# A change to a kernel

A Trainium2 kernel in raw Bass. Each change is traced through the code before it is run; then its result is given, and at the end why.

## The inputs

The reference program's inputs, by name, type and shape:

~~~text
x: float32 [32, 64, 128]
ctx_1024: float32 [32, 1601, 128]
mask_BxS2_bk0: bool [32, 1601]
L0_xattn_ln_x_g: float32 [128]
L0_xattn_ln_x_b: float32 [128]
L0_xattn_ln_l_g: float32 [128]
L0_xattn_ln_l_b: float32 [128]
L0_xattn_Wq: float32 [128, 1024]
L0_xattn_Wkv: float32 [128, 2048]
L0_xattn_Wout: float32 [1024, 128]
L0_xattn_ln_o_g: float32 [128]
L0_xattn_ln_o_b: float32 [128]
L0_attn_Wq: float32 [128, 128]
L0_attn_bq: float32 [128]
L0_attn_Wk: float32 [128, 128]
L0_attn_bk: float32 [128]
L0_attn_Wv: float32 [128, 128]
L0_attn_bv: float32 [128]
L0_attn_Wo: float32 [128, 128]
L0_attn_bo: float32 [128]
L0_attn_slopes: float32 [16]
L0_ffn_clip_x: float32 [1]
L0_ffn_clip_down: float32 [1]
L0_ffn_w_gate: float32 [352, 128]
L0_ffn_w_up: float32 [352, 128]
L0_ffn_w_down: float32 [128, 352]
~~~

## The kernel

This version passes the check below. Parts that the changes do not touch are left out, as marked.

~~~python
from contextlib import ExitStack
import numpy as np
import concourse.bass as bass
from concourse import mybir
F32 = mybir.dt.float32
F16 = mybir.dt.float16
BF16 = mybir.dt.bfloat16
U8 = mybir.dt.uint8
I32 = mybir.dt.int32
ALU = mybir.AluOpType
ACT = mybir.ActivationFunctionType
AX = mybir.AxisListType
B, M, N, D, H, E = 32, 64, 1601, 128, 16, 64
HQ = H * M
PAIRS = B // 2
P = 128
HALF = HQ // 2
LAG = 2
RING = 4
SRING = 2
EPS = 1e-5
AH, AE = 16, 8
FF = 352
FC = [(0, 128), (128, 128), (256, 96)]
TOK = B * M
# ... lines 26 to 29 left out
class Plan:
    def __init__(self, first, at):
# ... lines 32 to 34 left out
        self.CH = self.FULL + 1
        self.TILES = self.CH + 1
# ... lines 37 to 42 left out
        self.STEPS = len(self.steps)
        self.GROUPS = -(-self.CH // 4)
        self.PARTS = self.KEYS // 512 + 1
        self.JOB_T, self.JOB_Q = 0, self.GROUPS
        self.JOB_MAX = self.JOB_Q + 4
# ... lines 48 to 54 stand in the diff
    def chunk(self, tile):
        return self.CH - 1 if tile == 1 else tile - 2
    def jobs_at(self, t):
        steps = self.at["T"] + self.at["Q"] + self.at["MAX"] + [self.at["MT"]]
# ... lines 59 to 76 stand in the diff
    es = ExitStack()
    with es:
        sb = lambda name, shape, dt: es.enter_context(nc.sbuf_tensor(name, shape, dt))
        def happened(value):
            return not isinstance(value, int) or value > 0
# ... lines 82 to 127 left out
        s_kexp_ready = es.enter_context(nc.semaphore("kexp_ready"))
        s_lat_loaded = [es.enter_context(nc.semaphore(f"lat_loaded{k}")) for k in range(2)]
        s_lat_moments = es.enter_context(nc.semaphore("lat_moments"))
        s_lat_rstd = es.enter_context(nc.semaphore("lat_rstd"))
        s_lat_stored = es.enter_context(nc.semaphore("lat_stored"))
        s_lat_ve = es.enter_context(nc.semaphore("lat_ve"))
        s_lhat_ready = es.enter_context(nc.semaphore("lhat_ready"))
        s_lnT_ready = es.enter_context(nc.semaphore("lnT_ready"))
        s_lt_ready = es.enter_context(nc.semaphore("lt_ready"))
        s_mask32_ready = es.enter_context(nc.semaphore("mask32_ready"))
        s_mask_col = es.enter_context(nc.semaphore("mask_col"))
        s_maskbias_ready = es.enter_context(nc.semaphore("maskbias_ready"))
# ... lines 140 to 145 left out
        s_rstd_a = es.enter_context(nc.semaphore("rstd_a"))
        s_rstd_b = es.enter_context(nc.semaphore("rstd_b"))
# ... lines 148 to 156 stand in the diff
        s_raw_zero = es.enter_context(nc.semaphore("raw_zero"))
        s_rden_ready = es.enter_context(nc.semaphore("rden_ready"))
# ... lines 159 to 161 left out
        s_attn_b = es.enter_context(nc.semaphore("attn_b"))
        s_self_scores = es.enter_context(nc.semaphore("self_scores"))
# ... lines 164 to 180 left out
        s_values_done = es.enter_context(nc.semaphore("values_done"))
        s_vblk_ready = es.enter_context(nc.semaphore("vblk_ready"))
        s_x1_ready = es.enter_context(nc.semaphore("x1_ready"))
        s_x2_ready = es.enter_context(nc.semaphore("x2_ready"))
# ... lines 185 to 187 left out
        s_xhat_ready = es.enter_context(nc.semaphore("xhat_ready"))
        s_xmax_row = es.enter_context(nc.semaphore("xmax_row"))
        s_xmax_one = es.enter_context(nc.semaphore("xmax_one"))
# ... lines 191 to 208 stand in the diff
        qkc_l = sb("qkc_l", [P, 2, HQ], F16)
        qkl_h = sb("qkl_h", [P, HQ], F16)
        qkl_l = sb("qkl_l", [P, HQ], F16)
        mrow = sb("mrow", [1, HQ], F16)
        mT = sb("mT", [8, P], F16)
        mx = sb("mx", [P, 8, 4], F32)
# ... lines 215 to 225 stand in the diff
        rstd = sb("rstd", [P, WHOLE.CH], F32)
        a_h = sb("a_h", [P, 2, H, D], F16)
        a_l = sb("a_l", [P, 2, H, D], F16)
# ... lines 229 to 235 left out
        def words(at, *shape):
            n = int(np.prod(shape))
            v = arena[:, at:at + n]
            if len(shape) == 2:
                v = v.rearrange("p (a b) -> p a b", a=shape[0])
            if len(shape) == 3:
                v = v.rearrange("p (a b c) -> p a b c", a=shape[0], b=shape[1])
            return v
# ... lines 244 to 247 left out
        lat = words(11264, PAIRS, D)
        lt_hi = words(13312, 1024).bitcast(F16).rearrange("p (a b) -> p a b", a=PAIRS)
        lt_lo = words(8704, 1024).bitcast(F16).rearrange("p (a b) -> p a b", a=PAIRS)
# ... lines 251 to 256 left out
        diag = words(11872, D)
        lnT_all = x2_all[:, :, :].rearrange("p a b -> p (a b)").bitcast(F16).rearrange("p (a b) -> p a b", a=2)
        ltT_all = xf_all[:, :, :].rearrange("p a b -> p (a b)").bitcast(F16).rearrange("p (a b) -> p a b", a=2)
        z_c = [words(0, 2, HQ), words(2048, 2, HQ)]
# ... lines 261 to 267 stand in the diff
        xq32 = words(6144, 2048)
        hq = words(8192, 3072).bitcast(BF16).rearrange("p (a b) -> p a b", a=3)
        xq = words(11264, 1024).bitcast(BF16).rearrange("p (a b) -> p a b", a=PAIRS)
        xqT = words(12288, 1024).bitcast(BF16)
# ... lines 272 to 282 left out
        rows = {k: sb(f"row_{k}", [P, D], F32) for k in ("go", "bo", "abo", "abv")}
        cols = {k: sb(f"col_{k}", [P, 1], F32) for k in ("gx", "bx", "gl", "bl", "bq", "bk")}
        slope_row = sb("slope_row", [P, AH], F32)
        clip_row = sb("clip_row", [P, 2], F32)
# ... lines 287 to 292 stand in the diff
        early = sb("early", [P, 2], F32)
        early_flag = sb("early_flag", [P, 1], I32)
# ... lines 295 to 316 left out
        qT = sb("qT", [P, D], F32)
        kT = sb("kT", [P, D], F32)
# ... lines 319 to 327 left out
        bank = [es.enter_context(nc.psum_tensor(f"bank{k}", [P, 512], F32)) for k in range(8)]
        ubank, sbank, jbank, abank = bank[0:2], bank[2:4], bank[4:6], bank[6:8]
        SETUP = ([("wq", 0), ("wq", 1), ("early", 0)] + [("wk", k) for k in range(4)] + [("A", k) for k in range(8)]
# ... lines 331 to 345 left out
            cl, hg = divmod(k, 4)
            return t[:, cl, 8 * (hg // 2) + hg % 2:8 * (hg // 2) + 8:2, :]
# ... lines 348 to 360 stand in the diff
            for back in range(2):
                if since > back:
                    tail(plan, i - 1 - back, (j + 1 + back) % 2, s + back * 2 * plan.STEPS)
        def drain_pairs(plan, tail):
            for s in range(4 * plan.STEPS):
                if s < 2 * plan.STEPS:
                    tail(plan, PAIRS - 1, 1, s)
                    tail(plan, PAIRS - 2, 0, s + 2 * plan.STEPS)
                else:
                    tail(plan, PAIRS - 1, 1, s)
        block = es.enter_context(nc.Block())
        @block.sync
        def _(sp):
            def load_ctx(plan, b, par):
                mid = plan.FIRST + plan.FULL * P
                sp.dma_start(raw[:, par, 0:plan.FULL, :], ctx[bass.ds(b, 1), plan.FIRST:mid, :].rearrange("o (p c) d -> (o p) c d", c=plan.FULL)).then_inc(s_ctx_loaded[par], 16)
                for half in range(2 if plan.PAIRED else 1):
                    sp.dma_start(raw[M * half:M * half + plan.TAIL, par, plan.FULL, :], ctx[bass.ds(b, 1), mid:N, :].rearrange("o p d -> (o p) d")).then_inc(s_ctx_loaded[par], 16)
            def load_queries(n):
                sp.dma_start(lnT[:, :, :], lnT_dram[:, :, bass.ds(n * M, M)].rearrange("s d q -> d s q")).then_inc(s_lnT_loaded, 16)
            def load_latents(n, par):
# ... lines 382 to 388 stand in the diff
                sp.wait_ge(s_jobs_taken, n * plan.JOBS + plan.JOBS)
                sp.dma_start(mrow[0:1, :], mT[:, :]).then_inc(s_shift_loaded, 16)
# ... lines 391 to 398 left out
            def rden_rows(b, par, pair):
# ... lines 400 to 405 left out
                for odd in range(2):
                    sp.dma_start(rdenb[E * odd:E * odd + E, :, M * par:M * par + M], row[odd].partition_broadcast(E)).then_inc(s_den_loaded, 16)
            def load_x(p):
                if happened(p):
                    sp.wait_ge(s_x1_ready, p)
                sp.dma_start(xpair[:, :], x[bass.ds(p * 2, 2), :, :].rearrange("b q d -> (b q) d")).then_inc(s_x_loaded, 16)
            sp.dma_start(lat, x.rearrange("(a b) q d -> (b q) a d", b=2)).then_inc(s_in_lat, 16)
# ... lines 413 to 415 left out
            for k, w in (("go", lno_g), ("bo", lno_b), ("abo", a_bo), ("abv", a_bv)):
                sp.dma_start(rows[k][:, :], w.partition_broadcast(P)).then_inc(s_in_rows, 16)
# ... lines 418 to 422 left out
            def attention(plan):
# ... lines 424 to 432 stand in the diff
                sp.dma_start(lnT_dram.rearrange("s d q -> d s q"), lnT_all).then_inc(s_lat_stored, 16)
# ... lines 434 to 440 stand in the diff
                sp.wait_ge(s_jobs_made, plan.JOB_Q + 4)
# ... lines 442 to 451 left out
                def body(i, j, since, last):
                    for k in range(2):
                        b, par = i * 2 + k, k
# ... lines 455 to 461 stand in the diff
                        if not last:
                            sp.wait_ge(s_values_done, b * plan.STEPS + plan.LAT)
# ... lines 464 to 494 left out
        def _(pool):
# ... lines 496 to 499 left out
            g.memset(ident[:, :], 0.0).then_inc(s_pool_c, 1)
            g.memset(ones[:, :], 1.0)
            g.memset(bmask_tmp[:, :], 1.0)
            g.memset(nhalf[:, :], -0.5).then_inc(s_pool_c, 1)
            pool.wait_ge(s_pool_c, 2)
            g.affine_select(out=ident[:, :], in_=ident[:, :], pattern=[[-1, P]], compare_op=ALU.not_equal,
                            fill=1.0, base=0, channel_multiplier=1).then_inc(s_ident, 1)
            g.affine_select(out=blockmask[:, :], in_=bmask_tmp[:, :], pattern=[[-AE, AH]], compare_op=ALU.is_ge,
                            fill=0.0, base=0, channel_multiplier=1).then_inc(s_pool_c, 1)
# ... lines 509 to 521 stand in the diff
                g.memset(mask_bias[plan][:, :, :], 0.0)
            g.memset(hmax[:, :], 0.0).then_inc(s_consts, 1)
            pool.wait_ge(s_consts, 1)
            for r in range(2):
                pool.wait_ge(s_lat_moments, r + 1)
                g.tensor_tensor(sve[:, :], smv[:, :, 1], epsrow[:, :], ALU.add).then_inc(s_lat_ve, 1)
                pool.wait_ge(s_lat_ve, r + 1)
                g.tensor_tensor(srs[:, :], sve[:, :], nhalf[:, :], ALU.pow).then_inc(s_lat_rstd, 1)
            masked, count = setup_done("mask", WHOLE)
            pool.wait_ge(masked, count)
            def ahead(plan, n, par, t):
                at, CH = plan.at, plan.CH
                if t == at["RSTD"]:
                    pool.wait_ge(s_ctx_moments, n + 1)
                    g.tensor_tensor(ve[:, 0:CH], mv[:, 0:CH, 1], epsrow[:, 0:CH], ALU.add).then_inc(s_ctx_ve, 1)
                    pool.wait_ge(s_ctx_ve, n + 1)
                    g.tensor_tensor(rstd[:, 0:CH], ve[:, 0:CH], nhalf[:, 0:CH], ALU.pow).then_inc(s_ctx_rstd, 1)
                if t == at["MASK"]:
                    pool.wait_ge(s_xhat_ready, n + 1)
# ... lines 541 to 560 stand in the diff
                    r = (at["P0"], at["P1"]).index(s)
                    pool.wait_ge(s_moments_a, p * 2 + r + 1)
# ... lines 563 to 575 stand in the diff
                if s == at["P2"]:
                    pool.wait_ge(s_moments_b, p + 1)
                    g.tensor_tensor(sve[:, 2:3], smv[:, 2:3, 1], epsrow[:, 0:1], ALU.add).then_inc(s_ve_b, 1)
                    pool.wait_ge(s_ve_b, p + 1)
                    g.tensor_tensor(srs[:, 2:3], sve[:, 2:3], nhalf[:, 0:1], ALU.pow).then_inc(s_rstd_b, 1)
            def attention(plan):
                for t in range(plan.STEPS):
                    ahead(plan, 0, 0, t)
                for t in range(plan.STEPS):
                    prep(plan, 0, 0, t)
                    ahead(plan, 1, 1, t)
# ... lines 587 to 593 stand in the diff
                            ahead(plan, i * 2 + k + 2, k, t)
                        background(plan, i, j, since, s, tail)
# ... lines 596 to 602 left out
                drain_pairs(plan, tail)
# ... lines 604 to 609 left out
        def _(act):
# ... lines 611 to 641 left out
            def prep(plan, n, par, t):
                for j in plan.jobs_at(t):
                    bk = jbank[j % 2]
                    if j < plan.JOB_Q:
                        m, width = j - plan.JOB_T, min(4, plan.CH - 4 * (j - plan.JOB_T)) * P
                        act.wait_ge(s_jobs_made, n * plan.JOBS + j + 1)
                        a.activation(xtT_h[:, par, 512 * m:512 * m + width], bk[:, 0:width], ACT.Copy).then_inc(s_xtT_hi, 1)
                    elif j < plan.JOB_MAX:
                        q = j - plan.JOB_Q
                        act.wait_ge(s_jobs_made, n * plan.JOBS + j + 1)
                        hf, cl = divmod(q, 2)
                        col = slice(HALF * hf, HALF * hf + HALF)
                        if q == 1 and happened(n):
                            act.wait_ge(s_scores_ready, (n - 1) * plan.STEPS + plan.LAT)
                        if cl == 0:
                            a.activation(qkc_h[:, par, col], bk[:, :], ACT.Identity, bias=ident[:, 127:128]).then_inc(s_qk_hi, 1)
                        else:
                            a.activation(qkl_h[:, col], bk[:, :], ACT.Copy).then_inc(s_qk_hi, 1)
            def probs(plan, i, k, t):
# ... lines 661 to 679 stand in the diff
            def copy_latents_part(plan, b, pair, k, j, h):
                act.wait_ge(s_values_done, b * plan.STEPS + min(h + 1, plan.LAT))
                if k == 0 and h == 0 and happened(pair - 1):
                    act.wait_ge(s_attn_a, (pair - 2) * 3 + 1)
                a.activation(z_l[j][:, k, HALF * h:HALF * h + HALF], ubank[h][:, :], ACT.Copy).then_inc(s_ul_copied, 1)
            def tail(plan, p, j, s):
                at = plan.at
                if s == at["XHT_OUT"]:
                    act.wait_ge(s_attn_a, p * 3 + 2)
                    a.activation(xhT[:, :], abank[0][:, 0:P], ACT.Copy).then_inc(s_xhT_ready, 1)
                if s == at["QKV_OUT"]:
                    act.wait_ge(s_attn_a, p * 3 + 3)
                    if happened(p):
                        act.wait_ge(s_self_scores, 2 * p)
                    a.activation(qT[:, :], abank[0][:, 0:P], ACT.Identity, bias=cols["bq"][:, :])
                    a.activation(kT[:, :], abank[0][:, P:2 * P], ACT.Identity, bias=cols["bk"][:, :]).then_inc(s_qk_ready, 1)
                if s == at["EXP"]:
                    act.wait_ge(s_tsc_shifted, p + 1)
                    flat = tsc[:, :, :].rearrange("p h k -> p (h k)")
                    a.activation(flat, flat, ACT.Exp).then_inc(s_sprobs_ready, 1)
                if s in at["PT_OUT"]:
                    m = at["PT_OUT"].index(s)
                    act.wait_ge(s_attn_b, p * 7 + 3 + m)
                    a.activation(pT[:, 4 * m:4 * m + 4, :].rearrange("p h q -> p (h q)"), abank[1][:, :], ACT.Copy).then_inc(s_pT_ready, 1)
                if s == at["CXT_OUT"]:
                    act.wait_ge(s_attn_b, p * 7 + 6)
                    a.activation(cxT[:, :], abank[1][:, 0:P], ACT.Copy).then_inc(s_cxT_ready, 1)
            def attention(plan):
# ... lines 708 to 710 left out
                def body(i, j, since, last):
                    for s in range(2 * plan.STEPS):
                        k, t = divmod(s, plan.STEPS)
                        b = i * 2 + k
                        more = not (last and k == 1)
# ... lines 716 to 722 stand in the diff
                            copy_context_part(plan, b - 1, i - 1 + k, 1 - k, (j + 1 + k) % 2, t - LAG + 2)
# ... lines 724 to 739 left out
                drain_pairs(plan, tail)
# ... lines 741 to 764 left out
        def _(pe):
            mm = nc.tensor.matmul
# ... lines 767 to 769 left out
            for q, (kind, k) in enumerate(SETUP):
                bk = setup_bank(kind, k)
                if q >= 8:
                    emptied, count = setup_done(*SETUP[q - 8])
# ... lines 774 to 806 left out
                if kind == "A":
                    cl, hg = divmod(k, 4)
                    formed, count = setup_done("wk", 3)
                    pe.wait_ge(formed, count)
                    for c in range(4):
                        h = head_of(hg, c)
                        rws = slice(E * (h % 2), E * (h % 2) + E)
# ... lines 814 to 840 left out
            def job(plan, n, par, j):
# ... lines 842 to 850 left out
                elif j < plan.JOB_MAX:
                    if j == plan.JOB_Q:
                        pe.wait_ge(s_lnT_loaded, 16 * n + 16)
                    hf, cl = divmod(j - plan.JOB_Q, 2)
# ... lines 855 to 859 left out
                elif j < plan.JOB_MT:
# ... lines 861 to 868 left out
                    else:
                        rest = plan.KEYS - 512 * part
# ... lines 871 to 879 left out
            def scores(plan, i, k, t):
# ... lines 881 to 889 left out
                parts = [(bk[r * hf:r * hf + r, :] if half is None else bk[0:r, :], slice(HALF * hf, HALF * hf + HALF))
# ... lines 891 to 902 left out
                if tile == 0:
                    for dst, col in parts:
                        op = mm(dst, onesrow[0:1, 0:r], mrow[0:1, col], start=False, stop=True)
                op.then_inc(s_scores_ready, 1)
# ... lines 907 to 930 stand in the diff
                if s in at["ST1"]:
                    q = at["ST1"].index(s)
# ... lines 933 to 939 stand in the diff
                        for cl, z in enumerate((z_c, z_l)):
                            for odd in range(2):
                                col = slice((2 * c + odd) * E, (2 * c + odd) * E + E)
# ... lines 943 to 952 left out
                if s == at["XHT"]:
                    pe.wait_ge(s_xh_ready, p + 1)
                    nc.tensor.transpose(abank[0][:, 0:P], xh[:, :], ident[:, :]).then_inc(s_attn_a, 1)
                if s == at["QKV"]:
                    pe.wait_ge(s_xhT_ready, p + 1)
                    mm(abank[0][:, 0:P], awT[:, 0, :], xhT[:, :], start=True, stop=True)
                    mm(abank[0][:, P:2 * P], awT[:, 1, :], xhT[:, :], start=True, stop=True)
                    for k in range(2):
# ... lines 961 to 977 stand in the diff
                    if m == 1:
# ... lines 979 to 982 left out
                    op.then_inc(s_attn_b, 1)
                if s == at["PV"]:
                    pe.wait_ge(s_pT_ready, 2 * p + 2)
                    pe.wait_ge(s_vblk_ready, p + 1)
# ... lines 987 to 989 left out
                    op.then_inc(s_attn_b, 1)
                if s == at["CXT"]:
                    pe.wait_ge(s_cx_ready, p + 1)
                    nc.tensor.transpose(abank[1][:, 0:P], cx[:, :], ident[:, :]).then_inc(s_attn_b, 1)
                if s == at["WO"]:
                    pe.wait_ge(s_cxT_ready, p + 1)
                    mm(abank[1][:, 0:P], cxT[:, :], awT[:, 3, :], start=True, stop=True).then_inc(s_attn_b, 1)
            def attention(plan):
# ... lines 998 to 1000 left out
                def body(i, j, since, last):
                    for s in range(2 * plan.STEPS):
                        k, t = divmod(s, plan.STEPS)
                        b = i * 2 + k
                        more = not (last and k == 1)
                        scores(plan, i, k, t)
                        if more:
                            prep(plan, b + 1, 1 - k, t)
                        if t >= LAG:
                            values(plan, b, k, t - LAG)
                        elif since or k == 1:
                            values(plan, b - 1, 1 - k, t - LAG + plan.STEPS)
# ... lines 1013 to 1022 left out
                body(PAIRS - 2, 0, 2, False)
                body(PAIRS - 1, 1, 2, True)
                for t in range(plan.STEPS - LAG, plan.STEPS):
                    values(plan, B - 1, 1, t)
                drain_pairs(plan, tail)
                pe.wait_ge(s_probs_ready, B * plan.STEPS)
            pe.wait_ge(s_early_ready, 1)
            with pe.If(pe.value_load(early_flag[0:1, 0:1], min_val=0, max_val=1) == 0):
                attention(WINDOW)
            with pe.Else():
                attention(WHOLE)
# ... lines 1034 to 1037 left out
            mm(bank[0][:, P:P + 1], ones[0:1, :], fst[0:1, 1:2], start=True, stop=True).then_inc(s_xmax_ready, 1)
# ... lines 1039 to 1043 left out
            pe.wait_ge(s_x2_ready, PAIRS)
# ... lines 1045 to 1067 left out
        def _(dve):
# ... lines 1069 to 1121 left out
            for kind, k in SETUP:
# ... lines 1123 to 1131 left out
                if kind == "mask":
                    dve.wait_ge(s_setup_made, setup_made(kind, k))
                    view = lambda r, c0, c1: bk[0:r, c0 * B:c1 * B].rearrange("p (c b) -> p b c", b=B)
                    tail = P if k.PAIRED else k.TAIL
# ... lines 1136 to 1183 left out
            def ahead(plan, n, par, t):
                at, CH = plan.at, plan.CH
# ... lines 1186 to 1202 left out
            def prep(plan, n, par, t):
                at, CH, JOBS = plan.at, plan.CH, plan.JOBS
                for j in plan.jobs_at(t):
# ... lines 1206 to 1211 left out
                    elif j < plan.JOB_MAX:
                        q = j - plan.JOB_Q
                        dve.wait_ge(s_qk_hi, 4 * n + q + 1)
                        hf, cl = divmod(q, 2)
                        col = slice(HALF * hf, HALF * hf + HALF)
                        if cl == 0:
                            v.scalar_tensor_tensor(qkc_l[:, par, col], bk[:, :], ident[:, 127:128], qkc_h[:, par, col], ALU.add, ALU.subtract).then_inc(s_jobs_taken, 1)
                        else:
                            v.tensor_tensor(qkl_l[:, col], bk[:, :], qkl_h[:, col], ALU.subtract).then_inc(s_jobs_taken, 1)
# ... lines 1221 to 1226 left out
                            v.tensor_reduce(negm[:, :], mx[:, :, 0:plan.PARTS], AX.X, ALU.max, negate=True).then_inc(s_negm_ready, 1)
                    else:
# ... lines 1229 to 1246 stand in the diff
                    if happened(b):
                        dve.wait_ge(s_den_stored, 16 * b)
                    v.tensor_tensor(rcol[:, :], dcol[:, 0, :], dcol[:, 1, :], ALU.add).then_inc(s_dsum_ready, 1)
# ... lines 1250 to 1257 left out
            def tail(plan, p, j, s):
# ... lines 1259 to 1268 left out
                if s == at["X1"]:
# ... lines 1270 to 1277 left out
                    v.tensor_tensor(x1[:, :], t1[:, :], xpair[:, :], ALU.add).then_inc(s_x1_ready, 1)
# ... lines 1279 to 1284 left out
                if s == at["VBLK"]:
                    v.tensor_tensor(x1b[:, :], x1[:, :], rows["abo"][:, :], ALU.add)
                    dve.wait_ge(s_qk_ready, p + 1)
                    for half in range(2):
                        rws = slice(64 * half, 64 * half + 64)
                        for k in range(2):
                            src = abank[0][rws, (2 + k) * P:(3 + k) * P].rearrange("p (a b e) -> p a b e", b=2, e=AE)[:, :, half, :]
                            bias = rows["abv"][rws, :].rearrange("p (a b e) -> p a b e", b=2, e=AE)[:, :, half, :]
                            op = v.tensor_tensor(vblk[rws, k, :, 9 * half:9 * half + AE], src, bias, ALU.add)
                    op.then_inc(s_vblk_ready, 1)
# ... lines 1295 to 1301 stand in the diff
                        v.tensor_reduce(smax[:, :], tsc[:, :, :], AX.X, ALU.max).then_inc(s_smax_ready, 1)
                if s == at["CX"]:
                    dve.wait_ge(s_attn_b, p * 7 + 5)
                    src = abank[1][:, 0:8 * 18].rearrange("p (a b e) -> p a b e", b=2, e=AE + 1)
                    v.reciprocal(sden[:, :, :].unsqueeze(3), src[:, :, :, AE:AE + 1]).then_inc(s_sden_ready, 1)
                    dve.wait_ge(s_sden_ready, p + 1)
                    v.tensor_tensor(cx[:, :].rearrange("p (a b e) -> p a b e", b=2, e=AE), src[:, :, :, 0:AE],
                                    sden[:, :, :].unsqueeze(3).to_broadcast([P, 8, 2, AE]), ALU.mult).then_inc(s_cx_ready, 1)
                if s == at["X2"]:
                    dve.wait_ge(s_attn_b, p * 7 + 7)
                    v.tensor_tensor(x2[:, :], abank[1][:, 0:D], x1b[:, :], ALU.add).then_inc(s_x2_ready, 1)
                    dve.wait_ge(s_x2_ready, p + 1)
                    moments(x2[:, :], 2).then_inc(s_moments_b, 1)
                if s == at["XF"]:
# ... lines 1316 to 1320 left out
                    v.tensor_reduce(amax[:, bass.ds(p, 1)], xf, AX.X, ALU.max, apply_absolute_value=True).then_inc(s_pair_done, 1)
            def attention(plan):
# ... lines 1323 to 1328 left out
                def body(i, j, since, last):
                    for s in range(2 * plan.STEPS):
                        k, t = divmod(s, plan.STEPS)
                        b = i * 2 + k
# ... lines 1333 to 1339 stand in the diff
                            ahead(plan, b + 2, k, t)
                        if k == 1:
# ... lines 1342 to 1422 left out
~~~

## The check

Each version is built for the chip and then run in the instruction-level simulator with its race detector on. The run must end, and the outputs must be finite and agree with the reference within bounds. A version can fail by a data race, a semaphore race, a deadlock, NaN or inf, wrong values, a read of memory that it has not written, or a refusal by the build. The simulator fills memory that was never written with NaN and refuses most reads of bytes that still belong to an earlier tile. The race detector takes semaphore waits and drains, with what follows from them, as order. Queue order serves between TensorE's matmuls and transposes, except in the row-tile case below; on another engine it does not order a compute instruction's write after an earlier compute instruction's read, whatever the distance. It also counts as data races, when nothing orders them, two engines on one PSUM bank and 32-partition quadrant, reads included; two matmuls from different row tiles of one tiling mode into one bank and quadrant; and two Pool instructions in which different Q7 cores both read or both write the same 16 partitions, the cores being counted from each operand's start partition. A wait on an engine's compute instruction covers its earlier compute instructions. Most reads of SBUF or PSUM bytes last written under another tensor's name are refused, padding included.

## Change 1, to the kernel above

~~~diff
--- before.py
+++ after.py
@@ -48,7 +48,6 @@
         self.JOB_MT = self.JOB_MAX + 8 * self.PARTS
         self.JOBS = self.JOB_MT + 1
         self.at = at
-        self.POOL_LO = [t for t in range(self.STEPS) if t not in at["DVE_LO"]]
     def rows(self, t):
         tile, half = self.steps[t]
         return P if half is None or tile > 1 else (M, self.TAIL)[tile]
@@ -59,18 +58,18 @@
         return [j for j, step in enumerate(steps) if step == t]
 WHOLE = Plan(0, dict(
     STATS={14: (0, 5), 15: (5, 9), 16: (9, 13)}, AGGR=17, RSTD=18, XHAT=20, MASK=21,
-    T=[0.5, 1.5, 2.5, 3.5], Q=[4.5, 5.5, 6.5, 7.5], XT=8, XLO={9: (0, 3), 10: (3, 6), 11: (6, 9), 12: (9, 11), 13: (11, 13)},
+    T=[0.5, 1.5, 2.5, 3.5], Q=[4.5, 5.5, 6.5, 7.5], XV={8: (0, 3), 9: (3, 6), 10: (6, 9), 11: (9, 11), 12: (11, 13)},
     MAX=[11 + m // 3 + 0.5 * (m % 3 > 0) for m in range(32)], MT=23,
-    DVE_LO=[4, 5, 6, 7], RDEN=8,
+    RDEN=8,
     ST1=[10, 11, 14, 15], YN=[13, 17], ST2=17, M0=19, P0=19, X1=21, M1=22, P1=23, XH=24, XHT=25, XHT_OUT=26, QKV=27, QKV_OUT=28,
-    VBLK=29, KEXP=[30, 31], SC=[34, 36], ALIBI=[35, 37], SHIFT=38, EXP=40, PT=[41, 43], PT_OUT=[42, 44],
+    VBLK=29, KEXP=30, SC=34, ALIBI=[35, 37], SHIFT=38, EXP=40, PT=[41, 43], PT_OUT=[42, 44],
     PV=45, CX=47, CXT=48, CXT_OUT=49, WO=50, X2=51, P2=51, XF=53))
 WINDOW = Plan(N - 448, dict(
     STATS={1: (0, 4)}, AGGR=1, RSTD=2, XHAT=6, MASK=6,
-    T=[0], Q=[0, 1, 1, 1.5], XT=2, XLO={3: (0, 4)}, MAX=[2, 2.5, 3, 3.5, 4, 4.5, 4.5, 5], MT=5.5,
-    DVE_LO=[], RDEN=3,
+    T=[0], Q=[0, 1, 1, 1.5], XV={2: (0, 4)}, MAX=[2, 2.5, 3, 3.5, 4, 4.5, 4.5, 5], MT=5.5,
+    RDEN=3,
     ST1=[3, 4, 7, 8], YN=[6, 9], ST2=9, M0=10, P0=10, X1=11, M1=11, P1=12, XH=13, XHT=14, XHT_OUT=14, QKV=15, QKV_OUT=15,
-    VBLK=16, KEXP=[16, 17], SC=[18, 21], ALIBI=[18, 22], SHIFT=22, EXP=23, PT=[24, 25], PT_OUT=[24, 25],
+    VBLK=16, KEXP=16, SC=18, ALIBI=[18, 19], SHIFT=20, EXP=22, PT=[24, 25], PT_OUT=[24, 25],
     PV=26, CX=27, CXT=28, CXT_OUT=28, WO=29, X2=30, P2=30, XF=31))
 def program(nc, x, ctx, mask, lnx_g, lnx_b, lnl_g, lnl_b, wq, wkv, wout, lno_g, lno_b,
             a_wq, a_bq, a_wk, a_bk, a_wv, a_bv, a_wo, a_bo, slopes, clip_x, clip_d, w_gate, w_up, w_down, out):
@@ -148,9 +147,6 @@
         s_ve_a = es.enter_context(nc.semaphore("ve_a"))
         s_ve_b = es.enter_context(nc.semaphore("ve_b"))
         s_pool_c = es.enter_context(nc.semaphore("pool_c"))
-        s_probs_hi_ready = es.enter_context(nc.semaphore("probs_hi_ready"))
-        s_probs_lo_dve = es.enter_context(nc.semaphore("probs_lo_dve"))
-        s_probs_lo_pool = es.enter_context(nc.semaphore("probs_lo_pool"))
         s_probs_ready = es.enter_context(nc.semaphore("probs_ready"))
         s_qk_hi = es.enter_context(nc.semaphore("qk_hi"))
         s_qk_ready = es.enter_context(nc.semaphore("qk_ready"))
@@ -191,18 +187,16 @@
         s_xmax_ready = es.enter_context(nc.semaphore("xmax_ready"))
         s_xqT_ready = es.enter_context(nc.semaphore("xqT_ready"))
         s_xq_ready = es.enter_context(nc.semaphore("xq_ready"))
-        s_xt_hi_ready = es.enter_context(nc.semaphore("xt_hi_ready"))
         s_xtT_hi = es.enter_context(nc.semaphore("xtT_hi"))
-        s_xt_lo_ready = es.enter_context(nc.semaphore("xt_lo_ready"))
+        s_xv_ready = es.enter_context(nc.semaphore("xv_ready"))
         s_y_ready = es.enter_context(nc.semaphore("y_ready"))
         s_ctx_loaded = [es.enter_context(nc.semaphore(f"ctx_loaded{k}")) for k in range(2)]
         lnT_dram = nc.dram_tensor("lnT_dram", [2, D, TOK], F16).ap()
         ltT_dram = nc.dram_tensor("ltT_dram", [2, D, TOK], F16).ap()
-        lt_dram = nc.dram_tensor("lt_dram", [TOK, 2, D], F16).ap()
+        lt_dram = nc.dram_tensor("lt_dram", [TOK, D], F32).ap()
         den_dram = nc.dram_tensor("den_dram", [2, HQ], F32).ap()
         raw = sb("raw", [P, 2, WHOLE.CH, D], F32)
-        xt_h = sb("xt_h", [P, 2, WHOLE.CH, D], F16)
-        xt_l = sb("xt_l", [P, 2, WHOLE.CH, D], F16)
+        xv = sb("xv", [P, 2, WHOLE.CH, D], F32)
         xtT_h = sb("xtT_h", [P, 2, WHOLE.CH * P], F16)
         xtT_l = sb("xtT_l", [P, 2, WHOLE.CH * P], F16)
         qkc_h = sb("qkc_h", [P, 2, HQ], F16)
@@ -215,11 +209,9 @@
         negm = sb("negm", [P, 8], F32)
         maskbias = sb("maskbias", [P, 2, WHOLE.CH], F32)
         p32 = sb("p32", [P, RING, HALF], F32)
-        p_h = sb("p_h", [P, RING, HALF], F16)
-        p_l = sb("p_l", [P, RING, HALF], F16)
         lnT = sb("lnT", [P, 2, M], F16)
         ltT = sb("ltT", [P, 2, 2, M], F16)
-        lt = sb("lt", [P, 2, 2, D], F16)
+        lt = sb("lt", [P, 2, D], F32)
         st = sb("st", [P, WHOLE.CH, 6], F32)
         mv = sb("mv", [P, WHOLE.CH, 2], F32)
         ve = sb("ve", [P, WHOLE.CH], F32)
@@ -261,7 +253,7 @@
         z_l = [words(4096, 2, HQ), words(6144, 2, HQ)]
         rdenb = words(8192, 8, 2 * M)
         y_n = words(9216, 8, 2 * M)
-        kexp = words(10240, 2, AH, M)
+        kexp = words(10240, 2, AH // 2, M)
         tsc = words(12288, AH, M)
         pT = words(13312, 8, P)
         hT = words(0, 3, TOK)
@@ -287,6 +279,7 @@
         dist = sb("dist", [P, M], F32)
         alibi = sb("alibi", [P, AH, M], F32)
         blockmask = sb("blockmask", [P, AH], F32)
+        halfmask = sb("halfmask", [P, AH // 2], F32)
         bmask_tmp = sb("bmask_tmp", [P, AH], F32)
         mask_row = {p: sb(f"mask_row_{p.KEYS}", [P, B, p.CH], F32) for p in (WHOLE, WINDOW)}
         mask_bias = {p: sb(f"mask_bias_{p.KEYS}", [P, B, p.CH], F32) for p in (WHOLE, WINDOW)}
@@ -348,13 +341,6 @@
         by_head = lambda bk: bk[:, :].rearrange("p (h d) -> p h d", h=4)
         SETUP_ACT = sum(LAST[j] == "act" for j, _ in SETUP)
         SETUP_DVE = sum(LAST[j] == "dve" for j, _ in SETUP)
-        def rest_done(plan, b, t, back):
-            t -= back
-            if t < 0:
-                b, t = b - 1, t + plan.STEPS
-            if t in plan.at["DVE_LO"]:
-                return s_probs_lo_dve, b * len(plan.at["DVE_LO"]) + plan.at["DVE_LO"].index(t) + 1
-            return s_probs_lo_pool, b * len(plan.POOL_LO) + plan.POOL_LO.index(t) + 1
         def slot_of(plan, k, t):
             return (k * plan.STEPS + t) % RING
         def background(plan, i, j, since, s, tail):
@@ -382,7 +368,7 @@
                 cols_of = bass.ds(n * M, M)
                 sp.dma_start(ltT[:, par, :, :], ltT_dram[:, :, cols_of].rearrange("s d q -> d s q")).then_inc(s_lat_loaded[par], 16)
                 for half in range(2):
-                    sp.dma_start(lt[M * half:M * half + M, par, :, :], lt_dram[cols_of, :, :]).then_inc(s_lat_loaded[par], 16)
+                    sp.dma_start(lt[M * half:M * half + M, par, 0:127], lt_dram[cols_of, 0:127]).then_inc(s_lat_loaded[par], 16)
             def load_rows(plan, n, par):
                 sp.wait_ge(s_jobs_made, n * plan.JOBS + plan.JOB_MT)
                 sp.dma_start(xtT_h[127:128, par, 0:plan.CH * P], onesrow[:, 0:plan.CH * P]).then_inc(s_shift_loaded, 16)
@@ -424,9 +410,8 @@
                 sp.wait_ge(s_raw_zero, 1)
                 load_ctx(plan, 0, 0)
                 load_ctx(plan, 1, 1)
-                sp.wait_ge(s_lt_ready, 2)
-                sp.dma_start(lt_dram[:, 0, :].rearrange("(a p) d -> p a d", p=P), lt_hi).then_inc(s_lat_stored, 16)
-                sp.dma_start(lt_dram[:, 1, :].rearrange("(a p) d -> p a d", p=P), lt_lo).then_inc(s_lat_stored, 16)
+                sp.wait_ge(s_lhat_ready, 2)
+                sp.dma_start(lt_dram[:, 0:127].rearrange("(a p) d -> p a d", p=P), lat[:, :, 0:127]).then_inc(s_lat_stored, 16)
                 sp.wait_ge(s_lnT_ready, 2)
                 sp.dma_start(lnT[:, :, :], lnT_all[:, :, 0:M]).then_inc(s_lnT_loaded, 16)
                 sp.wait_ge(s_lnT_ready, 8)
@@ -434,7 +419,7 @@
                 stored, count = setup_done("ltT", 3)
                 sp.wait_ge(stored, count)
                 sp.dma_start(ltT_dram.rearrange("s d q -> d s q"), ltT_all).then_inc(s_lat_stored, 16)
-                sp.wait_ge(s_lat_stored, 64)
+                sp.wait_ge(s_lat_stored, 48)
                 load_latents(0, 0)
                 load_latents(1, 1)
                 sp.wait_ge(s_consts, 1)
@@ -455,7 +440,7 @@
                         pair, side = (i, j) if k == 1 else (i - 1, 1 - j)
                         more = not (last and k == 1)
                         if not last:
-                            sp.wait_ge(s_xt_lo_ready, b + 1)
+                            sp.wait_ge(s_xv_ready, b + 1)
                             load_ctx(plan, b + 2, par)
                         if since or k == 1:
                             den_rows(b - 1, 1 - par, side)
@@ -509,13 +494,16 @@
             pool.wait_ge(s_pool_c, 3)
             g.affine_select(out=blockmask[:, :], in_=blockmask[:, :], pattern=[[AE, AH]], compare_op=ALU.is_ge,
                             fill=0.0, base=AE - 1, channel_multiplier=-1).then_inc(s_pool_c, 1)
+            pool.wait_ge(s_pool_c, 4)
+            for hf in range(2):
+                g.tensor_copy(halfmask[64 * hf:64 * hf + 64, :], blockmask[64 * hf:64 * hf + 64, 8 * hf:8 * hf + 8])
             g.iota(dist[:, :], pattern=[[1, M]], base=0, channel_multiplier=-1, allow_small_or_imprecise_dtypes=True)
             g.memset(zrow[:, :], 0.0)
             g.memset(epsrow[:, :], EPS)
             g.memset(magic[:, :], MAGIC)
             g.memset(onesrow[:, :], 1.0)
-            g.memset(xt_l[:, :, :, 127:128], 0.0)
-            g.memset(xt_h[:, :, :, 127:128], 1.0)
+            g.memset(xv[:, :, :, 127:128], 1.0)
+            g.memset(lt[:, :, 127:128], 1.0)
             g.memset(vblk[:, :, :, :], 0.0).then_inc(s_pool_c, 1)
             for plan in (WHOLE, WINDOW):
                 g.memset(mask_row[plan][:, :, :], 0.0)
@@ -541,20 +529,16 @@
                     g.tensor_copy(raw[:, par, 0:CH, 127:128], mask_row[plan][:, bass.ds(n, 1), :].rearrange("p o c -> p c o")).then_inc(s_mask_col, 1)
             def prep(plan, n, par, t):
                 at, CH = plan.at, plan.CH
-                if t == at["XT"]:
-                    g.tensor_copy(maskbias[:, par, 0:CH], mask_bias[plan][:, bass.ds(n, 1), :].rearrange("p o c -> p (o c)")).then_inc(s_maskbias_ready, 1)
-                if t in at["XLO"]:
-                    c0, c1 = at["XLO"][t]
-                    pool.wait_ge(s_xt_hi_ready, n + 1)
-                    op = g.tensor_tensor(xt_l[:, par, c0:c1, 0:127], raw[:, par, c0:c1, 0:127], xt_h[:, par, c0:c1, 0:127], ALU.subtract)
+                if t in at["XV"]:
+                    c0, c1 = at["XV"][t]
+                    if c0 == 0:
+                        pool.wait_ge(s_xhat_ready, n + 1)
+                        if happened((n - 1) * plan.STEPS):
+                            pool.wait_ge(s_values_done, (n - 1) * plan.STEPS)
+                        g.tensor_copy(maskbias[:, par, 0:CH], mask_bias[plan][:, bass.ds(n, 1), :].rearrange("p o c -> p (o c)")).then_inc(s_maskbias_ready, 1)
+                    op = g.tensor_copy(xv[:, par, c0:c1, 0:127], raw[:, par, c0:c1, 0:127])
                     if c1 == CH:
-                        op.then_inc(s_xt_lo_ready, 1)
-            def rest(plan, i, k, t):
-                if t in plan.at["DVE_LO"]:
-                    return
-                gg, r, slot = (i * 2 + k) * plan.STEPS + t, plan.rows(t), slot_of(plan, k, t)
-                pool.wait_ge(s_probs_hi_ready, gg + 1)
-                g.tensor_tensor(p_l[0:r, slot, :], p32[0:r, slot, :], p_h[0:r, slot, :], ALU.subtract).then_inc(s_probs_lo_pool, 1)
+                        op.then_inc(s_xv_ready, 1)
             def tail(plan, p, j, s):
                 at = plan.at
                 if s in (at["P0"], at["P1"]):
@@ -563,13 +547,12 @@
                     g.tensor_tensor(sve[:, r:r + 1], smv[:, r:r + 1, 1], epsrow[:, 0:1], ALU.add).then_inc(s_ve_a, 1)
                     pool.wait_ge(s_ve_a, p * 2 + r + 1)
                     g.tensor_tensor(srs[:, r:r + 1], sve[:, r:r + 1], nhalf[:, 0:1], ALU.pow).then_inc(s_rstd_a, 1)
-                if s in at["KEXP"]:
-                    k = at["KEXP"].index(s)
+                if s == at["KEXP"]:
                     pool.wait_ge(s_qk_ready, p + 1)
                     if happened(2 * p):
                         pool.wait_ge(s_self_scores, 2 * p)
-                    g.tensor_tensor(kexp[:, k, :, :], kT[:, k * M:k * M + M].unsqueeze(1).to_broadcast([P, AH, M]),
-                                    blockmask[:, :].unsqueeze(2).to_broadcast([P, AH, M]), ALU.mult).then_inc(s_kexp_ready, 1)
+                    g.tensor_tensor(kexp, kT[:, :].rearrange("p (k m) -> p k m", k=2).unsqueeze(2).to_broadcast([P, 2, AH // 2, M]),
+                                    halfmask[:, :].unsqueeze(1).unsqueeze(3).to_broadcast([P, 2, AH // 2, M]), ALU.mult).then_inc(s_kexp_ready, 1)
                 if s == at["SHIFT"]:
                     pool.wait_ge(s_smax_ready, p + 1)
                     g.tensor_tensor(tsc[:, :, :], tsc[:, :, :], smax[:, :].unsqueeze(2).to_broadcast([P, AH, M]), ALU.subtract).then_inc(s_tsc_shifted, 1)
@@ -587,7 +570,6 @@
                 def body(i, j, since, last):
                     for s in range(2 * plan.STEPS):
                         k, t = divmod(s, plan.STEPS)
-                        rest(plan, i, k, t)
                         if not (last and k == 1):
                             prep(plan, i * 2 + k + 1, 1 - k, t)
                         if not last:
@@ -661,19 +643,12 @@
                 b = i * 2 + k
                 gg, tile, r, slot = b * plan.STEPS + t, plan.steps[t][0], plan.rows(t), slot_of(plan, k, t)
                 act.wait_ge(s_scores_ready, gg + 1)
-                formed, count = rest_done(plan, b, t, RING)
-                if happened(count):
-                    act.wait_ge(formed, count)
+                if happened(gg - RING + 1):
+                    act.wait_ge(s_values_done, gg - RING + 1)
                 if t == plan.LAT:
                     act.wait_ge(s_maskbias_ready, b + 1)
                 bias = zrow[0:r, :] if tile == 0 else maskbias[0:r, k, plan.chunk(tile):plan.chunk(tile) + 1]
                 a.activation(p32[0:r, slot, :], sbank[t % SRING][0:r, :], ACT.Exp, bias=bias).then_inc(s_probs_ready, 1)
-            def heads(plan, i, k, t):
-                gg, r, slot = (i * 2 + k) * plan.STEPS + t, plan.rows(t), slot_of(plan, k, t)
-                act.wait_ge(s_probs_ready, gg + 1)
-                if happened(gg - RING + 1):
-                    act.wait_ge(s_values_done, gg - RING + 1)
-                a.activation(p_h[0:r, slot, :], p32[0:r, slot, :], ACT.Copy).then_inc(s_probs_hi_ready, 1)
             def copy_context_part(plan, b, pair, k, j, h):
                 act.wait_ge(s_values_done, b * plan.STEPS + plan.STEPS - 1 + h)
                 a.activation(z_c[j][:, k, HALF * h:HALF * h + HALF], ubank[h][:, :], ACT.Copy).then_inc(s_uc_copied, 1)
@@ -716,7 +691,6 @@
                         if more:
                             prep(plan, b + 1, 1 - k, t - 0.5)
                         probs(plan, i, k, t)
-                        heads(plan, i, k, t)
                         if more:
                             prep(plan, b + 1, 1 - k, t)
                         if t in (LAG - 2, LAG - 1) and (since or k == 1):
@@ -907,24 +881,19 @@
             def values(plan, b, k, t):
                 tile, half = plan.steps[t]
                 slot = slot_of(plan, k, t)
-                formed, count = rest_done(plan, b, t, 0)
-                pe.wait_ge(formed, count)
+                pe.wait_ge(s_probs_ready, b * plan.STEPS + t + 1)
                 halves = (0, 1) if half is None else (half,)
                 if tile == 0 and happened(2 * b - 1 + max(halves)):
                     pe.wait_ge(s_uc_copied, 2 * b - 1 + max(halves))
                 if tile == 1:
                     pe.wait_ge(s_ul_copied, 2 * b + max(halves) + 1)
-                    pe.wait_ge(s_xt_lo_ready, b + 1)
+                    pe.wait_ge(s_xv_ready, b + 1)
                 r = M if half is None else plan.rows(t)
                 parts = [(ubank[hf], slice(r * hf, r * hf + r) if half is None else slice(0, r)) for hf in halves]
                 c = plan.chunk(tile)
-                v_h, v_l = (lt[:, k, 0, :], lt[:, k, 1, :]) if tile == 0 else (xt_h[:, k, c, :], xt_l[:, k, c, :])
+                rows_of = lt[:, k, :] if tile == 0 else xv[:, k, c, :]
                 for bk, at in parts:
-                    mm(bk[:, :], v_h[at, :], p_h[at, slot, :], start=tile < 2, stop=False)
-                for bk, at in parts:
-                    mm(bk[:, :], v_l[at, :], p_h[at, slot, :], start=False, stop=False)
-                for bk, at in parts:
-                    op = mm(bk[:, :], v_h[at, :], p_l[at, slot, :], start=False, stop=tile in (0, plan.TILES - 1))
+                    op = mm(bk[:, :], rows_of[at, :], p32[at, slot, :], start=tile < 2, stop=tile in (0, plan.TILES - 1))
                 op.then_inc(s_values_done, 1)
             def tail(plan, p, j, s):
                 at = plan.at
@@ -933,7 +902,7 @@
                     if q == 0:
                         pe.wait_ge(s_uc_copied, 4 * p + 4)
                         if happened(p):
-                            pe.wait_ge(s_vblk_ready, p)
+                            pe.wait_ge(s_self_scores, 2 * p - 1)
                     if q == 2:
                         pe.wait_ge(s_yn_done, 2 * p + 1)
                     for c in (2 * q, 2 * q + 1):
@@ -961,17 +930,16 @@
                         for half in range(2):
                             op = mm(abank[0][64 * half:64 * half + 64, (2 + k) * P:(3 + k) * P], xhT[:, k * M:k * M + M], awT[:, 2, :], start=True, stop=True)
                     op.then_inc(s_attn_a, 1)
-                if s in at["SC"]:
-                    hf = at["SC"].index(s)
-                    pe.wait_ge(s_kexp_ready, 2 * p + 2)
-                    if hf == 0 and happened(p):
+                if s == at["SC"]:
+                    pe.wait_ge(s_kexp_ready, p + 1)
+                    pe.wait_ge(s_vblk_ready, p + 1)
+                    if happened(p):
                         pe.wait_ge(s_x2_ready, p)
-                    if hf == 1:
-                        pe.wait_ge(s_self_scores, 2 * p + 1)
-                    for k in range(2):
-                        op = mm(abank[1][64 * k:64 * k + 64, :], qT[:, k * M:k * M + M],
-                                kexp[:, k, 8 * hf:8 * hf + 8, :], start=True, stop=True)
-                    op.then_inc(s_attn_b, 1)
+                    for hf in range(2):
+                        rws = slice(64 * hf, 64 * hf + 64)
+                        for k in range(2):
+                            op = mm(abank[hf][64 * k:64 * k + 64, :], qT[rws, k * M:k * M + M], kexp[rws, k, :, :], start=True, stop=True)
+                        op.then_inc(s_attn_b, 1)
                 if s in at["PT"]:
                     m = at["PT"].index(s)
                     pe.wait_ge(s_sprobs_ready, p + 1)
@@ -1229,18 +1197,8 @@
                         if happened(48 * n):
                             dve.wait_ge(s_shift_loaded, 48 * n)
                         v.tensor_copy(mT[:, :], bk[0:8, 0:P]).then_inc(s_jobs_taken, 1)
-                if t == at["XT"]:
-                    dve.wait_ge(s_xhat_ready, n + 1)
-                    if happened((n - 1) * plan.STEPS):
-                        dve.wait_ge(s_values_done, (n - 1) * plan.STEPS)
-                    v.tensor_copy(xt_h[:, par, 0:CH, 0:127], raw[:, par, 0:CH, 0:127]).then_inc(s_xt_hi_ready, 1)
             def ctx_count(plan, n, par):
                 return (n - par) * 8 * plan.CTX_DMAS + 16 * plan.CTX_DMAS
-            def rest(plan, i, k, t):
-                if t in plan.at["DVE_LO"]:
-                    gg, r, slot = (i * 2 + k) * plan.STEPS + t, plan.rows(t), slot_of(plan, k, t)
-                    dve.wait_ge(s_probs_hi_ready, gg + 1)
-                    v.tensor_tensor(p_l[0:r, slot, :], p32[0:r, slot, :], p_h[0:r, slot, :], ALU.subtract).then_inc(s_probs_lo_dve, 1)
             def normalise(plan, b, t):
                 if t == plan.at["RDEN"]:
                     dve.wait_ge(s_den_col, 32 * b + 32)
@@ -1295,7 +1253,7 @@
                 if s in at["ALIBI"]:
                     hf = at["ALIBI"].index(s)
                     dve.wait_ge(s_attn_b, p * 7 + 1 + hf)
-                    v.scalar_tensor_tensor(tsc[:, 8 * hf:8 * hf + 8, :], abank[1][:, :].rearrange("p (h k) -> p h k", k=M), AE ** -0.5,
+                    v.scalar_tensor_tensor(tsc[:, 8 * hf:8 * hf + 8, :], abank[hf][:, :].rearrange("p (h k) -> p h k", k=M), AE ** -0.5,
                                            alibi[:, 8 * hf:8 * hf + 8, :], ALU.mult, ALU.add).then_inc(s_self_scores, 1)
                     if hf == 1:
                         dve.wait_ge(s_self_scores, 2 * p + 2)
@@ -1333,7 +1291,6 @@
                         more = not (last and k == 1)
                         if more:
                             prep(plan, b + 1, 1 - k, t - 0.5)
-                        rest(plan, i, k, t)
                         if more:
                             prep(plan, b + 1, 1 - k, t)
                         if not last:
~~~

### Trace

**1. Hunks in order.**
- Plan: `POOL_LO` removed; `XV` replaces `XT`/`XLO`; `KEXP`, `SC` become single steps; WINDOW `ALIBI`, `SHIFT`, `EXP` move earlier.
- Semaphores: four removed, `s_xt_lo_ready` becomes `s_xv_ready`.
- Tensors: `lt_dram` F32 [TOK, D]; `xv` F32 replaces `xt_h`/`xt_l`; `p_h`/`p_l` removed; `lt` F32; `kexp` halved; `halfmask` new.
- `rest_done` removed.
- SP: `lt` load of columns 0:127; `lt_dram` stored from `lat` after `s_lhat_ready` 2; `s_lat_stored` 48; `load_ctx` waits `s_xv_ready`.
- Pool: `halfmask` copies, memsets of column 127; `prep` copies `maskbias`, `xv`; `rest` removed; one `kexp` product.
- ACT: `probs` waits `s_values_done`; `heads` removed.
- PE: `values` one fp32 matmul per part; ST1 waits `s_self_scores`; SC writes `abank[hf]` from rows `rws`.
- DVE: `XT`, `rest` removed; ALIBI reads `abank[hf]`.

**2. Space and legality.** `xv` takes 2·13·128·4 = 13312 bytes per partition, equal to the two F16 tensors. `lt` stays 1024 bytes; `p_h`, `p_l` free 8192; `halfmask` adds 32. The total falls. The `values` matmul has two F32 SBUF operands and 512 output columns, one bank. Pool touches SBUF only. The `kexp` operands have three free dimensions [2, 8, 64].

**3. `lt_dram` store.** Stores incrementing `s_lat_stored`: `lt_dram`, `lnT_dram`, `ltT_dram`, 3·16 = 48, matching the wait, which is the full count. Columns 0:127 are written and only 0:127 read back. Column 127 of `lt` comes from the Pool memset, issued before the memset that increments `s_consts`. The load never touches column 127.

Is `lat` overwritten during the store? `lat` is words 11264 to 13312; `diag` (11872) lies inside it, and `kexp`, now 10240 to 11264, no longer does. `tsc` (12288) is written in the tail, after values that need `load_latents`, which follows the wait for 48. The later writers of `lat`, the writer of `diag` and the increments of `s_lhat_ready` are left out.

**4. `halfmask`.** `s_pool_c` counts 1, 2 (memsets), 3, 4 (the two `blockmask` selects); the new wait for 4 covers the last select. Copy 0 uses partitions 0 to 63, copy 1 partitions 64 to 127. The Trainium skill, "GPSIMD Engine Reference", gives core k partitions 16k to 16k+15 and warns that consecutive Pool instructions are no barrier between cores. The check counts cores from each operand's start partition, so copy 1 has core 0 reading partitions 64 to 79 of `blockmask`, which in a full-width instruction belong to core 4. The earlier full-width select is ordered by the wait for 4. The two copies share no partitions. The next full-width read of `halfmask` is KEXP, after `pool.wait_ge(s_consts, 1)`, which covers both copies. No other unordered Pool reader of `blockmask` is printed.

Content: partition p keeps head p//8; `halfmask[p, h']` selects head 8·(p//64)+h'. SC half hf contracts rows 64hf to 64hf+63, heads 8hf to 8hf+7. Indices agree with `tsc[:, 8*hf:8*hf+8, :]`.

**5. `xv` and `maskbias`.** Writer for n, slot par = n%2, waits `s_values_done >= (n-1)·STEPS`: values of batch n−2, the slot's last reader, are complete. Those values waited on `s_probs_ready`, so ACT's reads of `maskbias` for n−2 are covered too. For n=0 and 1 the count is not positive and the slot is fresh. Later `XV` steps follow that wait on the same queue. Reader: `tile == 1` waits `s_xv_ready >= b+1`, incremented on the copy with `c1 == CH`, covering earlier copies. WINDOW: 448 keys give CH = 4, `XV={2: (0, 4)}` meets both `c0 == 0` and `c1 == CH`; WHOLE ends at 13.

`raw` reload: `load_ctx(b+2)` waits `s_xv_ready >= b+1`. Is PE's read of `raw` in the T jobs covered? Before, `XT` ran on DVE after DVE's own waits in the T jobs, and `s_xt_lo_ready` followed it through `s_xt_hi_ready`. That chain is gone: Pool's `XV` waits only `s_xhat_ready` and `s_values_done`. The SP queue supplies another: `load_rows(n)` waits `s_jobs_made >= n·JOBS + JOB_MT`, covering T jobs of n. Scores of batch b need `load_rows(b)` issued, so in the body it comes with the trip for b−1, ahead of `load_ctx(b+2)`. For b=0, SP waits `s_jobs_made >= JOB_Q + 4` before the body, which covers the T jobs. The call sites of `load_rows` are left out. Pool's own write of `raw[..., 127]` (MASK) follows `s_xhat_ready` n+1, and `xv` reads only 0:127.

**6. `p32` ring.** ACT writes slot gg%4 after `s_values_done >= gg−3`: values of step gg−4 done. gg=3 gives 0, skipped; gg=4 waits 1. PE reads after `s_probs_ready >= gg+1`. PE order: scores(gg), values(gg−2); ACT's wait needs values(gg−4), issued earlier. No cycle.

Paired parts (`half is None`) use rows 0:64 into `ubank[0]` and 64:128 into `ubank[1]`: different banks. Consecutive paired steps use the same row tile for each bank; full-height matmuls are another tiling mode.

**7. SC banks.** hf=0 uses row tile 0 into `abank[0]`, hf=1 row tile 64 into `abank[1]`: separate banks. `abank[0]` earlier readers: ACT QKV_OUT (covered through `s_kexp_ready`, as KEXP waits `s_qk_ready`), DVE VBLK (`s_vblk_ready >= p+1`). `abank[1]`: X2 of p−1 (`s_x2_ready >= p`). `s_attn_b` still gains two, so p·7+1+hf holds.

ALIBI hf=0 reads `abank[0]` while PE writes `abank[1]`: no collision. PT waits `s_sprobs_ready`, after both ALIBI reads.

**8. Next pair's ST1.** ST1 of p waits `s_self_scores >= 2p−1`: ALIBI hf=0 of p−1, the last read of `abank[0]`, which follows VBLK on DVE and so covers the removed wait. Deadlock? WHOLE STEPS: `MT=23`, XF 53; with STEPS about 26 or more, ALIBI 35 falls in the same 2·STEPS window, before the next ST1. WINDOW: STEPS = 8, 2·STEPS = 16; ALIBI 18 of p−1 runs at s=2, SC 18 at s=2 on PE, ST1 of p at s=3. SC precedes ST1 on PE, DVE's ALIBI at s=2 precedes its waits on ST1. KEXP and VBLK at s=0. The order holds.

Row-tile hazard: PV of p−1 and later SC into `abank[1]` are separated by `s_x2_ready`. ST1's banks and rows are left out; its wait orders it after SC hf=0.

`kexp` overwrite waits `s_self_scores >= 2p`, covering both SC reads. `qT` likewise. `tsc` in WINDOW: ALIBI hf=1 one step after hf=0; earlier readers PT of p−1 are covered through `s_x2_ready` and SC.

**9. Values.** fp32 operands replace the hi/lo split, so precision does not fall. `lat` replaces `lt_hi + lt_lo`; whether it holds the same normalised data at count 2 is left out.

**10. Weighing.** No printed line shows a fault. The riskiest new access is SC writing `abank[0]`, closed by `pe.wait_ge(s_vblk_ready, p + 1)` before and `s_self_scores >= 2p−1` after. The `raw` reload rests on SP waits whose call sites are partly hidden. Forecast: it passes.

Verdict before the run: it passes the check (chance of passing: 62 in 100).

### Result

The version failed with a data race.

~~~text
RaceCondition: Serialization hazard (Pool instruction with Q7 core 0 writing SBUF partitions 64-79 then Pool instruction with Q7 core 4 writing SBUF partitions 64-79): the earlier instruction is Pool instruction #16 and engine Pool is only synchronized with Pool instructions through #14 when the current instruction issues; two Q7 cores both reading, or both writing, the same 16 SBUF partitions at the same time can corrupt data and hang the Pool engine (seen on trn2 hardware). Make the Pool engine wait for the earlier instruction's completion before it issues the current one.
Earlier instruction:
I-1137 :  PL TensorCopy out=[dt.float32@halfmask_set+512:[[8, 64], [1, 8]]] in=[dt.float32@blockmask_set+1032:[[16, 64], [1, 8]]] 
Current instruction:
I-1138 :  PL Iota out=[dt.float32@dist_set:[[64, 128], [1, 64]]] pattern=[[1, 64]] base=0 channel_multiplier=-1 
~~~

## Trying a fix

The message pairs Pool instruction #16, the second halfmask TensorCopy (hf = 1), with the Iota into dist that follows it. The copy starts at partition 64, since 64 * hf = 64, so Q7 core 0 writes partitions 64-79. The full-width Iota starts at partition 0, so core 4 writes partitions 64-79. The added `pool.wait_ge(s_pool_c, 4)` precedes both copies, so Pool is synchronized only through #14. Step 4 noticed the shifted cores but weighed only sharers of halfmask and blockmask; the hazard concerns partitions, whatever the tensor. The added copy loop set it off. A repair can order every later full-width instruction, or keep core and partition aligned. Full width is preferable: blockmask is zero outside each partition's own head, so adding its two column halves gives halfmask exactly, without another semaphore count.

~~~diff
--- before.py
+++ after.py
@@ -496,6 +496,5 @@
                             fill=0.0, base=AE - 1, channel_multiplier=-1).then_inc(s_pool_c, 1)
             pool.wait_ge(s_pool_c, 4)
-            for hf in range(2):
-                g.tensor_copy(halfmask[64 * hf:64 * hf + 64, :], blockmask[64 * hf:64 * hf + 64, 8 * hf:8 * hf + 8])
+            g.tensor_tensor(halfmask[:, :], blockmask[:, 0:8], blockmask[:, 8:16], ALU.add)
             g.iota(dist[:, :], pattern=[[1, M]], base=0, channel_multiplier=-1, allow_small_or_imprecise_dtypes=True)
             g.memset(zrow[:, :], 0.0)
~~~

The sum starts at partition 0 on every operand, so core k keeps partitions 16k to 16k+15 beside the Iota and memsets. Partition p has its single one in column p//8, and the sum moves it to column p//8 modulo 8, as KEXP needs. The wait for 4 still covers the inputs and s_consts the readers; no count or space changes. The remaining risk is a hidden second fault, chiefly the raw reload, the lat store or the SC banks. Chance of passing: 77 in 100.

The patched version passed the check.

The run confirms that the check passes with `halfmask` formed by one full-width sum; the patched version was not run on a chip. The patch cures the fault: no Pool instruction there starts at partition 64 any more, and the values are the same. It adds no wait and gives up no part of the change. The printed code shows no other Pool compute instruction to mend. The `raw` reload and the `lat` store still rest partly on left-out lines.

## Why change 1 failed

The rule that decides is the check's own: cores are counted from each operand's start partition, and the 16 partitions are compared, not the tensor names. Before the change, `g.iota(dist[:, :], ...)` followed a full-width `affine_select`, so each core met its own partitions again and needed no wait. The message reports corruption and hangs seen on trn2; this kernel was not run on a chip.

The trace in hindsight. Step 4 went wrong. It counted correctly that "copy 1 has core 0 reading partitions 64 to 79", then looked only for other accesses to the same tensors: "No other unordered Pool reader of `blockmask` is printed." It never followed the write side of copy 1 to its neighbour on the queue, the line printed directly below the loop. The next printed Pool wait is `pool.wait_ge(s_consts, 1)`, after the iota and the memsets. Step 10's "No printed line shows a fault" is therefore false.

Step 8 used "STEPS about 26" and "STEPS = 8", which no printed line defines; they should have been marked as inferred. The byte counts of step 2 and the word ranges of step 3 recount correctly. The trace named no second fault.

To carry over. When a change places Pool compute instructions with different start partitions near each other, compare reads with reads and writes with writes, by partition and core, for every earlier or later Pool instruction that no wait orders against them, whatever tensor each one names. An unordered full-width neighbour writing the same partitions is a race under this check.
